# A change to a kernel

A Trainium2 kernel in Tile. Each change is traced through the code before it is run; then its result is given, and at the end why.

## The inputs

From the reference program:

~~~python
kernel_name = 'mk_macaron_d2_jaxref_r8_055f7f'
~~~

The reference program's inputs, by name, type and shape:

~~~text
L0_attn_x: float32 [4, 512, 128]
L0_attn_w_qkv: float32 [128, 384]
L0_attn_w_proj: float32 [128, 128]
L0_attn_b_proj: float32 [128]
L0_ffn_g1: float32 [128]
L0_ffn_Wq: float32 [128, 128]
L0_ffn_Wdkv: float32 [128, 64]
L0_ffn_Wuk: float32 [64, 128]
L0_ffn_Wuv: float32 [64, 128]
L0_ffn_Wo: float32 [128, 128]
L0_ffn_g2: float32 [128]
L0_ffn_gate_w: float32 [128, 8]
L0_ffn_w1: float32 [8, 128, 256]
L0_ffn_w2: float32 [8, 256, 128]
L1_attn_ln1_g: float32 [4, 128]
L1_attn_ln1_b: float32 [4, 128]
L1_attn_Wq: float32 [4, 128, 256]
L1_attn_bq: float32 [4, 256]
L1_attn_Wk: float32 [4, 128, 256]
L1_attn_bk: float32 [4, 256]
L1_attn_w_g: float32 [4, 256, 1]
L1_attn_Wp: float32 [4, 256, 256]
L1_attn_bp: float32 [4, 256]
L1_attn_Wf: float32 [4, 256, 128]
L1_attn_bf: float32 [4, 128]
L1_attn_ln2_g: float32 [4, 128]
L1_attn_ln2_b: float32 [4, 128]
L1_attn_W1: float32 [4, 128, 512]
L1_attn_b1: float32 [4, 512]
L1_attn_W2: float32 [4, 512, 128]
L1_attn_b2: float32 [4, 128]
L1_ffn_Wr: float32 [8, 128]
L1_ffn_Wqkv: float32 [8, 128, 384]
L1_ffn_Wo: float32 [8, 128, 128]
~~~

## The kernel

This version passes the check below. Parts that the changes do not touch are left out, as marked.

~~~python
from contextlib import ExitStack, contextmanager
import concourse.bass as bass
import concourse.tile as tile
from concourse import mybir
from concourse._compat import with_exitstack
from concourse.masks import make_causal_mask, make_identity
F32 = mybir.dt.float32
BF16 = mybir.dt.bfloat16
AF = mybir.ActivationFunctionType
ALU = mybir.AluOpType
AX = mybir.AxisListType
P = 128
B = 4
NC = 4
T = NC * P
NG = 4
NH = 16
HD = P // NH
GAP, LAG = 8, 2
NE = 8
FH = 2
KSEL = T // 8
NPAIR = NE // 2
DEPTH = 4
NROT = 64
HROT = NROT // 2
AT_T, AT_G, YG = P + NROT, P + NROT + 1, P + NROT + 1 + NE
NEG = -1.0e30
ROW_BF, ROW_B2, ROW_N = 0, 128, 256
COL_G1, COL_B1, COL_G2, COL_B2, COL_BP, COL_BH, COL_BQK, COL_N = 0, 1, 2, 3, 4, 6, 10, 14
@with_exitstack
# ... lines 32 to 38 stand in the diff
        with ExitStack() as st:
            for name, n in split.items():
                psum[name] = st.enter_context(tc.tile_pool(name=f"ps_{name}", bufs=n, space=bass.MemoryType.PSUM))
            ring["of"] = list(split)[:1]
            yield
    def bank():
        name = ring["of"][ring["at"] % len(ring["of"])]
        ring["at"] += 1
        return psum[name].tile([P, T], F32, tag=name, name="bank")
    X = const.tile([P, B, NC, P], F32, name="X")
# ... lines 49 to 75 stand in the diff
    places = const.tile([P, T], F32, name="places")
# ... lines 77 to 84 stand in the diff
            out=before,
            in_=ones[:, 0 : NE * NE].rearrange("p (e f) -> p e f", f=NE),
            pattern=[[1, NE], [-1, NE]],
            compare_op=ALU.is_gt,
# ... lines 89 to 92 left out
        nc.gpsimd.iota(
            slots, pattern=[[1, KSEL]], base=1, channel_multiplier=0, allow_small_or_imprecise_dtypes=True
# ... lines 95 to 99 left out
        for r in range(NPAIR):
            for i in range(2):
                nc.gpsimd.memset(mine[i * KSEL : (i + 1) * KSEL, r, 2 * r + i : 2 * r + i + 1], 1.0)
    def in_turn(runs):
        t = 0
        while runs:
            for start, run in list(runs):
                if start <= t and next(run, 0) == 0:
                    runs.remove((start, run))
            t += 1
    last_root = [None]
    def rsqrt(src, n):
# ... lines 112 to 114 left out
    def moments(src):
        st = small.tile([P, NC, 6], F32, name="st")
# ... lines 117 to 122 left out
    def ln_stats(src, eps):
        mv = moments(src)
        v = small.tile([P, NC], F32, name="v")
        nc.gpsimd.tensor_scalar(v, mv[:, :, 1], eps, None, ALU.add)
        return mv, rsqrt(v, NC)
    def ln_apply(dst, src, stats):
        mv, r = stats
        for c in range(NC):
            nc.vector.tensor_scalar(
                dst[:, c, :], src[:, c, :], mv[:, c, 0:1], r[:, c : c + 1], ALU.subtract, ALU.mult
            )
    def layernorm(dst, src, eps):
        ln_apply(dst, src, ln_stats(src, eps))
    def rms_stats(src, eps):
        mv = moments(src)
        v = small.tile([P, NC], F32, name="v")
        nc.vector.tensor_tensor(v, mv[:, :, 0], mv[:, :, 0], ALU.mult)
        nc.vector.scalar_tensor_tensor(v, v, eps, mv[:, :, 1], ALU.add, ALU.add)
        return rsqrt(v, NC)
    def rms_apply(dst, src, r):
        for c in range(NC):
            nc.vector.tensor_scalar(dst[:, c, :], src[:, c, :], r[:, c : c + 1], None, ALU.mult)
    def transposed(src):
        ps = bank()
        for c in range(NC):
            nc.tensor.transpose(ps[:, c * P : (c + 1) * P], src[:, c, :], ident)
        return ps
    def by_chunk(ps):
# ... lines 151 to 179 stand in the diff
            for i in range(2):
                nc.vector.memset(qAs[i], 0.0)
                nc.vector.memset(kAs[i], 0.0)
                nc.sync.dma_start(kAs[i][HD : P : 32, :, :], ones[0:4, :].unsqueeze(1).to_broadcast([4, NG, T]))
            PER = NG * NC
            mixed = set()
            class Task:
                def __init__(self, part, b, k):
                    self.part, self.b, self.k = part, b, k
                    self.causal = part != "full"
                    i = k % 2
                    self.qA, self.kA, self.vA = qAs[i], kAs[i], vAs[i]
                    self.ready = False
                def prepare(self):
                    b = self.b
                    while self.part == "full" and (0, b) not in mixed:
                        yield
                    h = wp.tile([P, NC, P], F32, name="h", bufs=1)
                    hT = wp.tile([P, T], F32, name="hT", bufs=1)
                    s = ln_stats(X[:, b], 1e-5)
                    yield
                    if self.part == "full":
                        ln_apply(h, X[:, b], s)
                        nc.gpsimd.tensor_tensor(
                            X[:, b], X[:, b], late["a_bo"].unsqueeze(1).to_broadcast([P, NC, P]), op=ALU.add
# ... lines 205 to 209 left out
                    else:
# ... lines 211 to 219 left out
                        src = wp.tile([64, T], F32, name="cT", bufs=1)
# ... lines 221 to 242 left out
                def values(self):
# ... lines 244 to 253 left out
                    heads = pv.rearrange("p (u s d) -> p u s d", s=2, d=HD)
# ... lines 255 to 267 left out
                def divided(self, half, oU):
# ... lines 269 to 274 left out
                    nc.vector.tensor_tensor(
                        self.o.rearrange("p c (j u s d) -> p (c j) u s d", u=2, s=2, d=HD)[:, :, half],
                        both[:, :, :, 0, :],
                        r.unsqueeze(3).to_broadcast([P, NC * 4, 2, HD]),
                        ALU.mult,
                    )
                def finish(self, half, oU):
# ... lines 282 to 286 left out
                    oT = wp.tile([P, T], F32, name="oT", bufs=1)
                    nc.scalar.copy(oT, transposed(self.o))
                    yield
                    po = bank()
                    w = late["a_wo"] if self.part == "full" else f_wo
# ... lines 292 to 295 left out
                    dst = (X if self.part == "full" else Y)[:, self.b]
                    nc.vector.tensor_tensor(dst, by_chunk(po), dst, ALU.add)
                    if self.part != "full":
                        background.append(gates(self))
            now = [0]
            background, beside, waiting, mixing = [], [], [], []
            def step_background():
                while background and next(background[0], 0) == 0:
                    background.pop(0)
# ... lines 305 to 312 stand in the diff
            def attention(tasks, loads):
                units = [(t, g, i) for t in tasks for g in range(NG) for i in range(NC)]
                nm, es, acc, later = {}, {}, {}, []
                def rows(t, i):
                    return (i + 1) * P if t.causal else T
                def first(t, i):
                    kc = NC - 1 - i if t.causal else i
                    return (kc * P if t.causal else 0), kc
                def maxima(n, j):
                    t, g, i = units[n]
                    ps = psum["score"].tile([P, T], F32, tag="score", name="score")
# ... lines 324 to 333 left out
                def reduce_max(n, j, ps):
                    t, g, i = units[n]
                    w = rows(t, i)
                    if (t, g) not in nm:
                        nm[t, g] = small.tile([P, NC * 4], F32, name="nm")
# ... lines 339 to 356 left out
                    ps = psum[ring].tile([P, T], F32, tag=ring, name="key")
# ... lines 358 to 366 left out
                def exponent(n, j, ps):
                    q0, _ = first(units[n][0], units[n][2])
# ... lines 369 to 371 left out
                def mask(n, j):
                    q0, _ = first(units[n][0], units[n][2])
# ... lines 374 to 383 left out
                def products(n, part):
                    t, g, i = units[n]
                    q0, kc = first(t, i)
                    mid = q0 + max(256, (T - q0) // 2)
                    lo, hi = (q0, min(mid, T)) if part == 0 else (min(mid, T), T)
                    half = g // 2
                    if g % 2 == 0 and i == 0 and part == 0:
                        acc[t, half] = psum["acc"].tile([P, T], F32, tag="acc", name="acc")
                    if lo < hi:
                        for j in range(4):
                            nc.tensor.matmul(
                                acc[t, half][32 * j : 32 * j + 32, lo:hi],
                                lhsT=t.vA[:, kc, 4 * j + g, :],
                                rhs=es[n][:, j, lo:hi],
                                start=(g % 2 == 0 and i == 0 and part == 0),
                                stop=(g % 2 == 1 and i == NC - 1),
                                skip_group_check=True,
                            )
                    if part == 1:
                        es.pop(n)
                        if g % 2 == 1 and i == NC - 1:
                            oU = wp.tile([P, T], F32, name="oU")
                            nc.scalar.copy(oU, acc.pop((t, half)))
                            background.append(t.finish(half, oU))
                for n in range(len(units) + GAP + LAG):
# ... lines 409 to 412 left out
                    x = n - GAP if 0 <= n - GAP < len(units) else None
                    y = n - GAP - LAG if 0 <= n - GAP - LAG < len(units) else None
                    if n % PER == 1 and n // PER + 1 < len(tasks):
                        t = tasks[n // PER + 1]
# ... lines 417 to 426 stand in the diff
                            reduce_max(s, j, ps)
                        for j, ps in zip(xj, xp):
                            exponent(x, j, ps)
# ... lines 430 to 455 stand in the diff
                for c in range(NC):
                    nc.tensor.matmul(
                        pl[:, c * NE : (c + 1) * NE],
                        lhsT=tT[:, c * P : (c + 1) * P],
                        rhs=f_gate,
# ... lines 461 to 472 stand in the diff
                nc.gpsimd.tensor_tensor(
                    same.rearrange("p c e f -> p c (e f)"),
                    same.rearrange("p c e f -> p c (e f)"),
                    before.rearrange("p e f -> p (e f)").unsqueeze(1).to_broadcast([P, NC, NE * NE]),
# ... lines 477 to 515 stand in the diff
                        for f in range(FH):
                            nc.tensor.matmul(
                                py[:, i * P : (i + 1) * P],
                                lhsT=hids[e][:, f, c * P : (c + 1) * P],
                                rhs=late["f_w2"][:, e, f, :],
                                start=(f == 0),
                                stop=(f == FH - 1),
                            )
                    for i in range(2):
                        c = 2 * k + i
# ... lines 526 to 531 stand in the diff
                yield from hidden(0, 0)
                yield from hidden(0, 1)
                for e in range(NE):
                    for k in range(2):
                        if e + 1 < NE:
                            yield from hidden(e + 1, k)
                        yield from combine(e, k)
                nc.gpsimd.tensor_tensor(acc, acc, Y[:, b], op=ALU.add)
                nc.vector.scalar_tensor_tensor(X[:, b], acc, 0.5, X[:, b], ALU.mult, ALU.add)
                mixed.add((task.k // (2 * B), b))
            parts = ["latent", "full", "latent"]
            tasks = [Task(part, b, B * i + b) for i, part in enumerate(parts) for b in range(B)]
            for _ in tasks[0].prepare():
                pass
            with tc.issue_after(last_root[0]):
                for vA in vAs:
                    nc.gpsimd.memset(vA, 0.0)
# ... lines 549 to 620 stand in the diff
                        r = 2 * k + i
                        for c in range(NC):
# ... lines 623 to 643 stand in the diff
                        e = 2 * r + i
                        nc.tensor.matmul(
                            ps[i * KSEL : (i + 1) * KSEL, 0 : 3 * P],
                            lhsT=xg[:, e * KSEL : (e + 1) * KSEL],
                            rhs=late["m_wqkv"][:, e, :],
# ... lines 649 to 651 left out
                    both = ps[:, 0 : 2 * P].rearrange("p (k n) -> p k n", k=2)
                    halves = both[:, :, 0:NROT].rearrange("p k (h n) -> p k h n", h=2)
                    cos = xs[:, r, P : P + HROT].unsqueeze(1).unsqueeze(1).to_broadcast([P, 2, 2, HROT])
# ... lines 655 to 670 stand in the diff
                for r in range(NPAIR):
                    cols = slice(r * P, (r + 1) * P)
                    nc.tensor.matmul(pscore[:, cols], lhsT=qT[:, cols], rhs=kT[:, cols], start=True, stop=False)
                    nc.tensor.matmul(pscore[:, cols], lhsT=ident_h, rhs=paired, start=False, stop=True)
                nm = small.tile([P, NPAIR], F32, name="nmp")
# ... lines 676 to 682 stand in the diff
                        pscore[:, r * P : (r + 1) * P],
                        AF.Exp,
                        bias=nm[:, r : r + 1],
                        scale=P**-0.5,
                        accum_out=total[:, r : r + 1],
# ... lines 688 to 700 stand in the diff
                for r in range(NPAIR):
# ... lines 702 to 708 stand in the diff
                for e in range(NE):
                    r0 = (e % 2) * KSEL
                    nc.tensor.matmul(
                        pw[r0 : r0 + KSEL, (e // 2) * P : (e // 2 + 1) * P],
                        lhsT=av[:, e * KSEL : (e + 1) * KSEL],
                        rhs=late["m_wo"][:, e, :],
# ... lines 715 to 721 stand in the diff
                for c in range(NC):
                    for r in range(NPAIR):
                        nc.tensor.matmul(
                            po[:, c * P : (c + 1) * P],
                            lhsT=back[:, r, c * P : (c + 1) * P],
                            rhs=xp[:, r, :],
                            start=(r == 0),
                            stop=(r == NPAIR - 1),
                        )
# ... lines 731 to 740 stand in the diff
                in_=ident,
                pattern=[[0, P]],
                compare_op=ALU.is_ge,
                fill=-1.0,
                base=P - 2,
                channel_multiplier=-1,
            )
# ... lines 748 to 755 stand in the diff
                bqk = wp.tile([P, 2 * A], F32, name="bqk")
                nc.sync.dma_start(bqk, a["l_bqk"][i])
                wpT = wp.tile([P, 2, A], F32, name="wpT")
# ... lines 759 to 761 left out
                w1 = wp.tile([P, 4 * P], F32, name="w1")
                nc.sync.dma_start(w1, a["l_w1"][i])
                w2 = wp.tile([P, 4, P], F32, name="w2")
                nc.sync.dma_start(w2, a["l_w2"][i].rearrange("(h p) n -> p h n", p=P))
                for _ in range(3):
                    yield
                L = wp.tile([P, P], F32, name="L")
                nc.vector.tensor_scalar(
                    L[:, 0 : P - 1], fold[:, 0 : P - 1], cols[:, COL_G1 : COL_G1 + 1], None, ALU.mult
# ... lines 771 to 773 left out
                ps = bank()
# ... lines 775 to 792 left out
                wa = wp.tile([P, A + P + 1], F32, name="wa")
                nc.vector.tensor_tensor(wa[:, 0:A], ps[:, 0:A], bqk[:, 0:A], ALU.add)
                wk = wp.tile([P, A], F32, name="wk")
                nc.vector.tensor_tensor(wk, ps[:, A : 2 * A], bqk[:, A : 2 * A], ALU.add)
                yield
                ps = bank()
# ... lines 799 to 803 left out
                nc.scalar.copy(wT, by_chunk(ps))
                nc.vector.tensor_tensor(
                    wT[:, :, P - 1], wT[:, :, P - 1], cols[:, COL_BQK : COL_BQK + 4], ALU.add
                )
                yield
                ps = bank()
# ... lines 810 to 813 left out
                nc.vector.tensor_copy(wa[:, A : A + P + 1], ps[:, 0 : P + 1])
                yield
                ps = bank()
                for f in range(2):
                    nc.tensor.matmul(ps[:, 0:P], lhsT=ones[:, 0:P], rhs=bpw[:, f, :], start=(f == 0), stop=(f == 1))
# ... lines 819 to 829 stand in the diff
                    mv = moments(y)
                    v = small.tile([P, NC], F32, name="v")
                    nc.gpsimd.tensor_scalar(v, mv[:, :, 1], 1e-6, None, ALU.add)
                    r = rsqrt(v, NC)
                    yield
                    for c in range(NC):
                        nc.vector.tensor_scalar(
# ... lines 837 to 841 left out
                            ALU.mult,
                        )
                    nc.gpsimd.tensor_tensor(y, y, crow.unsqueeze(1).to_broadcast([P, NC, P]), op=ALU.add)
                    yield
                    hT = wp.tile([P, T], F32, name=f"hT{b}", bufs=1)
                    nc.scalar.copy(hT, transposed(h))
                    yield
                    ss = small.tile([P, NC, 2], F32, name="ss")
                    pq = wp.tile([P, NC, P + 1], F32, name="pq")
                    for c in range(NC):
                        lhsT = hT[:, c * P : (c + 1) * P]
                        pa, pb = bank(), bank()
                        nc.tensor.matmul(pa[:, 0 : A + P + 1], lhsT=lhsT, rhs=wa, start=True, stop=True)
                        nc.tensor.matmul(pb[:, 0:A], lhsT=lhsT, rhs=wk, start=True, stop=True)
# ... lines 856 to 935 left out
                    nc.scalar.activation(
# ... lines 937 to 939 left out
                        scale=cols[:, COL_G2 : COL_G2 + 1],
# ... lines 941 to 943 left out
                    hid = wp.tile([P, 4, T], F32, name="hid")
                    for f in range(4):
                        ps = bank()
                        nc.tensor.matmul(ps, lhsT=w1[:, f * P : (f + 1) * P], rhs=h2T, start=True, stop=True)
                        nc.scalar.activation(hid[:, f, :], ps, AF.Gelu, bias=cols[:, COL_BH + f : COL_BH + f + 1])
                        yield
                    pm = bank()
                    for c in range(NC):
                        for f in range(4):
                            nc.tensor.matmul(
                                pm[:, c * P : (c + 1) * P],
                                lhsT=hid[:, f, c * P : (c + 1) * P],
                                rhs=w2[:, f, :],
                                start=(f == 0),
                                stop=(f == 3),
                            )
                        if c % 2 == 1:
# ... lines 961 to 979 stand in the diff
        return np.asarray(inputs[name])
    d = {"x": get("L0_attn_x")}
    d["f_cols"] = np.stack([get("L0_ffn_g1"), get("L0_ffn_g2")], axis=1)
    d["f_wq"] = get("L0_ffn_Wq")
    d["f_wdkv"] = get("L0_ffn_Wdkv")
    d["f_wuk"] = get("L0_ffn_Wuk")
    d["f_wuv"] = get("L0_ffn_Wuv")
    d["f_wo"] = get("L0_ffn_Wo")
    d["f_gate"] = get("L0_ffn_gate_w")
    d["f_w1"] = get("L0_ffn_w1")
    d["f_w2"] = get("L0_ffn_w2")
    w = get("L0_attn_w_qkv")
    d["a_wq"] = w[:, 0:P]
    d["a_wk"] = w[:, P : 2 * P]
    d["a_wv"] = w[:, 2 * P : 3 * P]
    d["a_wo"] = get("L0_attn_w_proj")
    d["a_bo"] = get("L0_attn_b_proj")
    d["m_wr"] = get("L1_ffn_Wr").T
    d["m_wqkv"] = get("L1_ffn_Wqkv")
    half = NROT // 2
    d["m_wo"] = get("L1_ffn_Wo")
# ... lines 1001 to 1003 left out
    d["m_trig"] = np.concatenate([cos, sin, np.arange(T, dtype=f32)[:, None]], axis=1)
# ... lines 1005 to 1033 left out
~~~

## The check

Each version is built for the chip and then run in the instruction-level simulator with its race detector on. The run must end, and the outputs must be finite and agree with the reference within bounds. A version can fail by a data race, a semaphore race, a deadlock, NaN or inf, wrong values, a read of memory that it has not written, or a refusal by the build. The simulator fills memory that was never written with NaN and refuses most reads of bytes that still belong to an earlier tile. Tile gives a tile its slot at its first write; tiles of one tag take their slots in the order in which the code first writes them, while other ready work may be reordered; a deadlock over slots is found when the kernel is built.

## Change 1, to the kernel above

~~~diff
--- before.py
+++ after.py
@@ -32,7 +32,7 @@
 def tile_macaron(ctx: ExitStack, tc: tile.TileContext, a: dict, out: bass.AP):
     nc = tc.nc
     const = ctx.enter_context(tc.tile_pool(name="const", bufs=1))
-    small = ctx.enter_context(tc.tile_pool(name="small", bufs=4))
+    small = ctx.enter_context(tc.tile_pool(name="small", bufs=10))
     psum, ring = {}, {"of": [], "at": 0}
     @contextmanager
     def banks(**split):
@@ -49,27 +49,17 @@
     Y = const.tile([P, B, NC, P], F32, name="Y")
     for b in range(B):
         nc.sync.dma_start(X[:, b], a["x"][b].rearrange("(c p) d -> p c d", p=P))
-    def load(name, shape, src, eng=nc.scalar):
-        t = const.tile(shape, F32, name=f"sb_{name}")
-        eng.dma_start(t, src)
+    def load(name, shape, src, pool):
+        t = pool.tile(shape, F32, name=f"sb_{name}", bufs=1)
+        nc.scalar.dma_start(t, src)
         return t
-    f_cols = load("f_cols", [P, 2], a["f_cols"])
-    f_wdkv = load("f_wdkv", [P, 64], a["f_wdkv"])
-    f_wq = load("f_wq", [P, P], a["f_wq"])
-    f_wuk = load("f_wuk", [64, P], a["f_wuk"])
-    f_wuv = load("f_wuv", [64, P], a["f_wuv"])
-    f_wo = load("f_wo", [P, P], a["f_wo"])
-    f_gate = load("f_gate", [P, NE], a["f_gate"])
     ident = const.tile([P, P], F32, name="ident")
     make_identity(nc, ident)
     mhalf = const.tile([P, 8], F32, name="mhalf")
     nc.gpsimd.memset(mhalf, -0.5)
     ones = const.tile([P, T], F32, name="ones")
     nc.gpsimd.memset(ones, 1.0)
-    zeros = const.tile([4, T], F32, name="zeros")
-    nc.vector.memset(zeros, 0.0)
     ident_h = const.tile([P, P], BF16, name="ident_h")
-    causal = const.tile([P, T], F32, name="causal")
     paired = const.tile([P, P], BF16, name="paired")
     before = const.tile([P, NE, NE], F32, name="before")
     slots = const.tile([P, KSEL], F32, name="slots")
@@ -77,8 +67,6 @@
     mine = const.tile([P, NPAIR, NE], F32, name="mine")
     def constants():
         nc.gpsimd.tensor_copy(ident_h, ident)
-        nc.gpsimd.memset(causal, 0.0)
-        make_causal_mask(nc, causal[:, T - P : T], mask_val=NEG)
         make_causal_mask(nc, paired, mask_val=NEG)
         nc.gpsimd.memset(paired[KSEL:P, 0:KSEL], NEG)
         nc.gpsimd.affine_select(
@@ -151,29 +139,41 @@
         return ps.rearrange("p (c d) -> p c d", d=P)
     late = {}
     def load_late(names):
-        for name, shape, src in names:
-            t = const.tile(shape, F32, name=f"sb_{name}")
+        for name, shape, src, pool in names:
+            t = pool.tile(shape, F32, name=f"sb_{name}", bufs=1)
             tc.keep_in_program_order(nc.sync.dma_start(t, src))
             late[name] = t
-    mixture_loads = [
-        ("f_w1", [P, NE, FH * P], a["f_w1"].rearrange("e d f -> d e f")),
-        ("f_w2", [P, NE, FH, P], a["f_w2"].rearrange("e (h p) d -> p e h d", p=P)),
-    ]
-    full_loads = [(n, [P, P], a[n]) for n in ("a_wq", "a_wk", "a_wv", "a_wo")]
-    full_loads.append(("a_bo", [P, P], a["a_bo"].partition_broadcast(P)))
     second_loads = [
-        ("m_wr", [P, NE], a["m_wr"]),
-        ("m_wqkv", [P, NE, 3 * P], a["m_wqkv"].rearrange("e i j -> i e j")),
-        ("m_wo", [P, NE, P], a["m_wo"].rearrange("e j i -> j e i")),
-        ("l_cols", [P, DEPTH, COL_N], a["l_cols"]),
-        ("l_rows", [P, DEPTH, ROW_N], a["l_rows"].partition_broadcast(P)),
+        ("m_wr", [P, NE], a["m_wr"], const),
+        ("m_wqkv", [P, NE, 3 * P], a["m_wqkv"].rearrange("e i j -> i e j"), const),
+        ("m_wo", [P, NE, P], a["m_wo"].rearrange("e j i -> j e i"), const),
+        ("l_cols", [P, DEPTH, COL_N], a["l_cols"], const),
+        ("l_rows", [P, DEPTH, ROW_N], a["l_rows"].partition_broadcast(P), const),
     ]
     def first_layer():
         with (
             banks(mix=2, score=3, key=2, acc=1),
-            tc.tile_pool(name="wp", bufs=2) as wp,
-            tc.tile_pool(name="heads", bufs=1) as hp,
+            tc.tile_pool(name="mixture", bufs=2, side="right") as xp,
+            ExitStack() as until_mixed,
         ):
+            wp = until_mixed.enter_context(tc.tile_pool(name="wp", bufs=2, side="right"))
+            hp = until_mixed.enter_context(tc.tile_pool(name="heads", bufs=1, side="right"))
+            f_wq = load("f_wq", [P, P], a["f_wq"], wp)
+            f_wdkv = load("f_wdkv", [P, 64], a["f_wdkv"], wp)
+            f_wuk = load("f_wuk", [64, P], a["f_wuk"], wp)
+            f_wuv = load("f_wuv", [64, P], a["f_wuv"], wp)
+            f_wo = load("f_wo", [P, P], a["f_wo"], wp)
+            f_cols = load("f_cols", [P, 2], a["f_cols"], xp)
+            f_gate = load("f_gate", [P, NE], a["f_gate"], xp)
+            mixture_loads = [
+                ("f_w1", [P, NE, FH * P], a["f_w1"].rearrange("e d f -> d e f"), xp),
+                ("f_w2", [P, NE, FH, P], a["f_w2"].rearrange("e (h p) d -> p e h d", p=P), xp),
+            ]
+            full_loads = [(n, [P, P], a[n], wp) for n in ("a_wq", "a_wk", "a_wv", "a_wo")]
+            full_loads.append(("a_bo", [P, P], a["a_bo"].partition_broadcast(P), wp))
+            zeros = hp.tile([4, T], F32, name="zeros")
+            nc.vector.memset(zeros, 0.0)
+            causal = hp.tile([P, T], F32, name="causal")
             qAs = [hp.tile([P, NG, T], F32, name=f"qA{i}") for i in range(2)]
             kAs = [hp.tile([P, NG, T], F32, name=f"kA{i}") for i in range(2)]
             vAs = [hp.tile([P, NC, NH, 32], F32, name=f"vA{i}") for i in range(2)]
@@ -305,8 +305,8 @@
                 for run in list(beside):
                     if next(run, 0) == 0:
                         beside.remove(run)
-            def step_mixture():
-                if not mixing and waiting:
+            def step_mixture(early):
+                if not early and not mixing and waiting:
                     mixing.append(waiting.pop(0))
                 if mixing and next(mixing[0], 0) == 0:
                     mixing.pop()
@@ -417,10 +417,10 @@
                         background.append(t.prepare())
                         beside.append(t.place())
                     todo, later[:] = later[:], []
-                    mixed_in = bool(mixing or waiting)
                     for part in range(2):
+                        step_mixture(True)
                         sj, xj = (0, 1) if part == 0 else (2, 3), (2, 3) if part == 0 else (0, 1)
-                        ring = "mix" if part == 1 and not mixed_in else "key"
+                        ring = "mix" if part == 1 and not mixing else "key"
                         sp = [maxima(s, j) for j in sj] if s is not None else []
                         xp = [shifted(x, j, ring) for j in xj] if x is not None else []
                         for j, ps in zip(sj, sp):
@@ -430,26 +430,22 @@
                         if x is not None and units[x][0].causal:
                             mask(x, xj[0])
                         if y is not None:
-                            for k in range(2) if mixed_in and part == 0 else () if mixed_in else (part,):
-                                products(y, k)
+                            products(y, part)
                         if part == 0:
                             for f in todo:
                                 f()
-                        if part == 1 or not mixed_in or n % 2 == 0:
-                            step_background()
-                        if part == 1:
-                            for _ in range(2):
-                                step_mixture()
+                        step_background()
+                        step_mixture(False)
                     if s is not None and units[s][2] == NC - 1:
                         later.append(lambda t=units[s][0], g=units[s][1]: place_maxima(t, g))
             def gates(task):
                 b = task.b
                 s = rms_stats(Y[:, b], 1e-6)
                 yield
-                h = wp.tile([P, NC, P], F32, name="h", bufs=1)
+                h = xp.tile([P, NC, P], F32, name="h", bufs=1)
                 rms_apply(h, Y[:, b], s)
                 yield
-                tT = wp.tile([P, T], F32, name="tT")
+                tT = xp.tile([P, T], F32, name="tT")
                 nc.scalar.activation(tT, transposed(h), AF.Copy, scale=f_cols[:, 1:2])
                 yield
                 pl = bank()
@@ -461,12 +457,12 @@
                         start=True,
                         stop=True,
                     )
-                lg = wp.tile([P, NC, NE], F32, name="lg")
+                lg = xp.tile([P, NC, NE], F32, name="lg")
                 nc.vector.tensor_copy(lg, pl[:, 0 : NC * NE].rearrange("p (c e) -> p c e", e=NE))
                 mine = lg.unsqueeze(3).to_broadcast([P, NC, NE, NE])
                 theirs = lg.unsqueeze(2).to_broadcast([P, NC, NE, NE])
-                more = wp.tile([P, NC, NE, NE], F32, name="more", bufs=1)
-                same = wp.tile([P, NC, NE, NE], F32, name="same", bufs=1)
+                more = xp.tile([P, NC, NE, NE], F32, name="more", bufs=1)
+                same = xp.tile([P, NC, NE, NE], F32, name="same", bufs=1)
                 nc.vector.tensor_tensor(more, theirs, mine, ALU.is_gt)
                 nc.vector.tensor_tensor(same, theirs, mine, ALU.is_equal)
                 yield
@@ -477,39 +473,40 @@
                     op=ALU.mult,
                 )
                 nc.gpsimd.tensor_tensor(more, more, same, op=ALU.add)
-                top = wp.tile([P, NC], F32, name="top")
+                top = xp.tile([P, NC], F32, name="top")
                 nc.vector.tensor_reduce(top, lg, axis=AX.X, op=ALU.max)
                 nc.vector.tensor_tensor(lg, lg, top.unsqueeze(2).to_broadcast([P, NC, NE]), ALU.subtract)
                 yield
-                rank = wp.tile([P, NC, NE], F32, name="rank")
+                rank = xp.tile([P, NC, NE], F32, name="rank")
                 nc.vector.tensor_reduce(rank, more, axis=AX.X, op=ALU.add)
-                ex = wp.tile([P, NC, NE], F32, name="ex")
+                ex = xp.tile([P, NC, NE], F32, name="ex")
                 nc.scalar.activation(ex, lg, AF.Exp)
                 waiting.append(experts(task, tT, rank, ex))
             def experts(task, tT, rank, ex):
                 b = task.b
-                comb = wp.tile([P, NC, NE], F32, name="comb")
+                comb = xp.tile([P, NC, NE], F32, name="comb")
                 nc.vector.scalar_tensor_tensor(comb, rank, 1.5, ex, ALU.is_lt, ALU.mult)
-                s = wp.tile([P, NC], F32, name="s")
+                s = xp.tile([P, NC], F32, name="s")
                 nc.vector.tensor_reduce(s, comb, axis=AX.X, op=ALU.add)
                 nc.vector.tensor_scalar(s, s, 2.0, None, ALU.mult)
-                rs = wp.tile([P, NC], F32, name="rs")
+                rs = xp.tile([P, NC], F32, name="rs")
                 nc.vector.reciprocal(rs, s)
                 nc.vector.tensor_tensor(comb, comb, rs.unsqueeze(2).to_broadcast([P, NC, NE]), ALU.mult)
-                acc = wp.tile([P, NC, P], F32, name="sum")
+                acc = xp.tile([P, NC, P], F32, name="sum")
                 hids, yes = {}, {}
                 def hidden(e, f):
                     if f == 0:
-                        hids[e] = wp.tile([P, FH, T], F32, name="hid")
+                        hids[e] = xp.tile([P, FH, T], F32, name="hid")
                     ph = bank()
                     nc.tensor.matmul(ph, lhsT=late["f_w1"][:, e, f * P : (f + 1) * P], rhs=tT, start=True, stop=True)
-                    th = wp.tile([P, T], F32, name="th")
+                    th = xp.tile([P, T], F32, name="th")
                     nc.scalar.activation(th, ph, AF.Tanh, scale=0.5)
+                    yield
                     nc.vector.scalar_tensor_tensor(hids[e][:, f, :], th, 1.0, ph, ALU.add, ALU.mult)
                     yield
                 def combine(e, k):
                     if k == 0:
-                        yes[e] = acc if e == 0 else wp.tile([P, NC, P], F32, name="ye")
+                        yes[e] = acc if e == 0 else xp.tile([P, NC, P], F32, name="ye")
                     py = bank()
                     for i in range(2):
                         c = 2 * k + i
@@ -526,6 +523,7 @@
                         nc.scalar.activation(
                             yes[e][:, c, :], py[:, i * P : (i + 1) * P], AF.Copy, scale=comb[:, c, e : e + 1]
                         )
+                    yield
                     if k == 1 and e > 0:
                         nc.gpsimd.tensor_tensor(acc, acc, yes[e], op=ALU.add)
                     yield
@@ -549,72 +547,110 @@
                     split = vA.rearrange("p c (u s) k -> p (c u) s k", s=2)
                     for i in range(2):
                         nc.gpsimd.memset(split[:, :, i, 16 * i + HD : 16 * i + 2 * HD], 1.0)
+                nc.gpsimd.memset(causal, 0.0)
+                make_causal_mask(nc, causal[:, T - P : T], mask_val=NEG)
                 constants()
             for g in range(NG):
                 tasks[0].spread(g, nc.scalar)
             tasks[0].values()
             attention(tasks, {0: mixture_loads, PER: full_loads, 2 * PER: second_loads})
+            while background or beside:
+                step_mixture(True)
+                step_background()
+                step_mixture(False)
+            until_mixed.close()
             ring["of"] = ["mix", "key", "score"]
-            while background or beside or waiting or mixing:
-                step_background()
-                step_mixture()
-    def chosen_attention():
-        with tc.tile_pool(name="moa", bufs=2) as wp, tc.tile_pool(name="top", bufs=1) as tp:
-            m_yg = [tp.tile([P, NC, YG], F32, name=f"m_yg{b}") for b in range(B)]
+            top["pool"] = ctx.enter_context(tc.tile_pool(name="top", bufs=1))
+            picked = {}
+            first = choose(list(range(B - 1)), picked)
+            while waiting or mixing:
+                step_mixture(True)
+                step_mixture(False)
+                if all((1, b) in mixed for b in range(B - 1)):
+                    next(first, 0)
+            for _ in first:
+                pass
+            return picked
+    top = {}
+    def choose(batches, picked):
+        tp = top["pool"]
+        n = NE * len(batches)
+        sg = tp.tile([P, NC, B * NE], F32, name="gates")[:, :, 0:n]
+        lg = tp.tile([P, NC, B * NE], F32, name="lgs")[:, :, 0:n]
+        ygs = []
+        for i, b in enumerate(batches):
+            yg = tp.tile([P, NC, YG], F32, name="yg", bufs=B)
+            ygs.append(yg)
+            nc.sync.dma_start(yg[:, :, P:AT_G], a["m_trig"].rearrange("(c p) j -> p c j", p=P))
+            s = ln_stats(X[:, b], 1e-5)
+            yield
+            ln_apply(yg[:, :, 0:P], X[:, b], s)
+            yield
+            yT = tp.tile([P, T], F32, name="yT")
+            nc.scalar.copy(yT, transposed(yg[:, :, 0:P]))
+            yield
             pl = bank()
-            for b in range(B):
-                yg = m_yg[b]
-                nc.sync.dma_start(yg[:, :, P:AT_G], a["m_trig"].rearrange("(c p) j -> p c j", p=P))
-                layernorm(yg[:, :, 0:P], X[:, b], 1e-5)
-                yT = wp.tile([P, T], F32, name="yT")
-                nc.scalar.copy(yT, transposed(yg[:, :, 0:P]))
+            for c in range(NC):
+                nc.tensor.matmul(
+                    pl[:, c * NE : (c + 1) * NE], lhsT=yT[:, c * P : (c + 1) * P], rhs=late["m_wr"], start=True, stop=True
+                )
+            nc.vector.tensor_copy(
+                lg[:, :, i * NE : (i + 1) * NE], pl[:, 0 : NC * NE].rearrange("p (c e) -> p c e", e=NE)
+            )
+            yield
+        ez = tp.tile([P, NC, B * NE], F32, name="ez")[:, :, 0:n]
+        nc.scalar.activation(ez, lg, AF.Abs)
+        nc.scalar.activation(ez, ez, AF.Exp, scale=-1.0)
+        nc.vector.scalar_tensor_tensor(sg, lg, 0.0, ez, ALU.is_ge, ALU.max)
+        nc.vector.tensor_scalar(ez, ez, 1.0, None, ALU.add)
+        nc.vector.reciprocal(ez, ez)
+        nc.vector.tensor_tensor(sg, sg, ez, ALU.mult)
+        yield
+        pr = bank()
+        for c in range(NC):
+            nc.tensor.transpose(pr[0:n, c * P : (c + 1) * P], sg[:, c, :], ident)
+        left = tp.tile([B * NE, T], F32, name="left", bufs=3)[0:n]
+        nc.vector.tensor_copy(left, pr[0:n, :])
+        for i, yg in enumerate(ygs):
+            nc.gpsimd.tensor_copy(yg[:, :, AT_G : AT_G + NE], sg[:, :, i * NE : (i + 1) * NE])
+        yield
+        for i in range(KSEL // 8):
+            m8 = tp.tile([B * NE, 8], F32, name="m8", bufs=2)[0:n]
+            nc.vector.max(m8, left)
+            nxt = tp.tile([B * NE, T], F32, name="left", bufs=3)[0:n]
+            nc.vector.match_replace(out=nxt, in_to_replace=m8, in_values=left, imm_value=-1.0)
+            left = nxt
+            if i % 2 == 1:
+                yield
+        sel = tp.tile([B * NE, T], F32, name="left", bufs=3)[0:n]
+        nc.vector.tensor_scalar(sel, left, 0.0, None, ALU.is_lt)
+        slot = tp.tile([B * NE, T], F32, name="left", bufs=3)[0:n]
+        nc.vector.tensor_tensor_scan(slot, ones[0:n, :], sel, 0.0, ALU.mult, ALU.add)
+        nc.vector.tensor_tensor(slot, slot, sel, ALU.mult)
+        yield
+        pt = bank()
+        for c in range(NC):
+            nc.tensor.transpose(pt[:, c * n : (c + 1) * n], slot[:, c * P : (c + 1) * P], ident[0:n, 0:n])
+        byt = tp.tile([P, NC, B * NE], F32, name="byt", bufs=2)[:, :, 0:n]
+        nc.vector.tensor_copy(byt, pt[:, 0 : NC * n].rearrange("p (c r) -> p c r", c=NC))
+        for i, b in enumerate(batches):
+            picked[b] = ygs[i], byt[:, :, i * NE : (i + 1) * NE]
+    def second_layer(first):
+        with (
+            banks(one=8),
+            tc.tile_pool(name="moa", bufs=1) as mp,
+            tc.tile_pool(name="add", bufs=2) as wp,
+            tc.tile_pool(name="one", bufs=1) as hp,
+        ):
+            def heads(b, yg, byt):
+                pick = mp.tile([P, NC, NE, KSEL], F32, name="pick")
                 for c in range(NC):
-                    at = c * 32 + b * NE
-                    nc.tensor.matmul(
-                        pl[:, at : at + NE], lhsT=yT[:, c * P : (c + 1) * P], rhs=late["m_wr"], start=True, stop=True
-                    )
-            n = NC * 32
-            ez = tp.tile([P, n], F32, name="ez")
-            nc.scalar.activation(ez, pl[:, 0:n], AF.Abs)
-            nc.scalar.activation(ez, ez, AF.Exp, scale=-1.0)
-            gates = tp.tile([P, NC, 32], F32, name="gates")
-            flat = gates.rearrange("p c r -> p (c r)")
-            nc.vector.scalar_tensor_tensor(flat, pl[:, 0:n], 0.0, ez, ALU.is_ge, ALU.max)
-            nc.vector.tensor_scalar(ez, ez, 1.0, None, ALU.add)
-            nc.vector.reciprocal(ez, ez)
-            nc.vector.tensor_tensor(flat, flat, ez, ALU.mult)
-            pr = bank()
-            for c in range(NC):
-                nc.tensor.transpose(pr[0:32, c * P : (c + 1) * P], gates[:, c, :], ident)
-            left = tp.tile([32, T], F32, name="sg")
-            nc.vector.tensor_copy(left, pr[0:32, :])
-            for b in range(B):
-                nc.gpsimd.tensor_copy(m_yg[b][:, :, AT_G : AT_G + NE], gates[:, :, b * NE : (b + 1) * NE])
-            for i in range(KSEL // 8):
-                m8 = tp.tile([32, 8], F32, name="m8", bufs=2)
-                nc.vector.max(m8, left)
-                nxt = tp.tile([32, T], F32, name="left", bufs=2)
-                nc.vector.match_replace(out=nxt, in_to_replace=m8, in_values=left, imm_value=-1.0)
-                left = nxt
-            sel = tp.tile([32, T], F32, name="sel")
-            nc.vector.tensor_scalar(sel, left, 0.0, None, ALU.is_lt)
-            slot = tp.tile([32, T], F32, name="slot")
-            nc.vector.tensor_tensor_scan(slot, ones[0:32, :], sel, 0.0, ALU.mult, ALU.add)
-            nc.vector.tensor_tensor(slot, slot, sel, ALU.mult)
-            pt = bank()
-            for c in range(NC):
-                nc.tensor.transpose(pt[:, c * 32 : (c + 1) * 32], slot[:, c * P : (c + 1) * P], ident[0:32, 0:32])
-            byt = tp.tile([P, NC, 32], F32, name="byt")
-            nc.vector.tensor_copy(byt, pt[:, 0:n].rearrange("p (c r) -> p c r", c=NC))
-            def stream(b):
-                pick = wp.tile([P, NC, NE, KSEL], F32, name="pick")
-                for c in range(NC):
-                    at = byt[:, c, b * NE : (b + 1) * NE].unsqueeze(2).to_broadcast([P, NE, KSEL])
+                    at = byt[:, c, :].unsqueeze(2).to_broadcast([P, NE, KSEL])
                     nc.vector.tensor_tensor(
                         pick[:, c], at, slots.unsqueeze(1).to_broadcast([P, NE, KSEL]), ALU.is_equal
                     )
                 yield
-                xs = wp.tile([P, NPAIR, YG], F32, name="xs")
+                xs = mp.tile([P, NPAIR, YG], F32, name="xs", bufs=2)
                 for k in range(2):
                     ps = bank().rearrange("p (i n) -> p i n", i=2)
                     for i in range(2):
@@ -623,21 +659,21 @@
                             nc.tensor.matmul(
                                 ps[:, i, 0:YG],
                                 lhsT=pick[:, c, 2 * r : 2 * r + 2, :].rearrange("p e s -> p (e s)"),
-                                rhs=m_yg[b][:, c, :],
+                                rhs=yg[:, c, :],
                                 start=(c == 0),
                                 stop=(c == NC - 1),
                             )
                     (nc.scalar.copy if k else nc.vector.tensor_copy)(xs[:, 2 * k : 2 * k + 2, :], ps[:, :, 0:YG])
                     yield
-                xg = wp.tile([P, T], F32, name="xg")
+                xg = mp.tile([P, T], F32, name="xg")
                 nc.scalar.copy(xg, transposed(xs[:, :, 0:P]))
                 own = small.tile([P, NPAIR, NE], F32, name="own")
                 nc.gpsimd.tensor_tensor(own, xs[:, :, AT_G : AT_G + NE], mine, op=ALU.mult)
                 gate = small.tile([P, NPAIR], F32, name="gate")
                 nc.vector.tensor_reduce(gate, own, axis=AX.X, op=ALU.add)
                 yield
-                qk = wp.tile([P, NPAIR, 2, P], F32, name="qk")
-                v = wp.tile([P, NPAIR, P], F32, name="v")
+                qk = mp.tile([P, NPAIR, 2, P], F32, name="qk")
+                v = mp.tile([P, NPAIR, P], F32, name="v", bufs=2)
                 for r in range(NPAIR):
                     ps = bank()
                     for i in range(2):
@@ -655,16 +691,16 @@
                     sin = xs[:, r, P + HROT : P + NROT].unsqueeze(1).to_broadcast([P, 2, HROT])
                     turned = qk[:, r, :, 0:NROT].rearrange("p k (h n) -> p k h n", h=2)
                     nc.vector.tensor_tensor(turned, halves, cos, ALU.mult)
-                    other = wp.tile([P, 2, 2, HROT], F32, name="other")
+                    other = mp.tile([P, 2, 2, HROT], F32, name="other", bufs=2)
                     nc.vector.scalar_tensor_tensor(other[:, :, 0, :], halves[:, :, 1, :], -1.0, sin, ALU.mult, ALU.mult)
                     nc.vector.tensor_tensor(other[:, :, 1, :], halves[:, :, 0, :], sin, ALU.mult)
                     nc.scalar.copy(qk[:, r, :, NROT:P], both[:, :, NROT:P])
                     nc.scalar.copy(v[:, r, :], ps[:, 2 * P : 3 * P])
                     nc.gpsimd.tensor_tensor(turned, turned, other, op=ALU.add)
                     yield
-                qT = wp.tile([P, T], F32, name="qT")
+                qT = mp.tile([P, T], F32, name="qT")
                 nc.scalar.copy(qT, transposed(qk[:, :, 0, :]))
-                kT = wp.tile([P, T], F32, name="kT")
+                kT = mp.tile([P, T], F32, name="kT")
                 nc.vector.tensor_copy(kT, transposed(qk[:, :, 1, :]))
                 yield
                 pscore = bank()
@@ -676,7 +712,7 @@
                 nc.vector.tensor_reduce(nm, by_chunk(pscore), axis=AX.X, op=ALU.max, negate=True)
                 nc.vector.tensor_scalar(nm, nm, P**-0.5, None, ALU.mult)
                 total = small.tile([P, NPAIR], F32, name="totalp")
-                e_ = wp.tile([P, NPAIR, P], F32, name="e_")
+                e_ = mp.tile([P, NPAIR, P], F32, name="e_")
                 for r in range(NPAIR):
                     nc.scalar.activation(
                         e_[:, r, :],
@@ -688,13 +724,13 @@
                     )
                 rt = small.tile([P, NPAIR], F32, name="rtp")
                 nc.vector.reciprocal(rt, total)
-                back = wp.tile([P, NPAIR, T], F32, name="back")
+                back = mp.tile([P, NPAIR, T], F32, name="back")
                 for r in range(NPAIR):
                     nc.vector.tensor_scalar(
                         back[:, r, :], places, xs[:, r, AT_T : AT_T + 1], gate[:, r : r + 1], ALU.is_equal, ALU.mult
                     )
                 yield
-                eT = wp.tile([P, NPAIR, P], F32, name="eT")
+                eT = mp.tile([P, NPAIR, P], F32, name="eT")
                 nc.vector.tensor_copy(eT, by_chunk(transposed(e_)))
                 yield
                 pav = bank()
@@ -702,7 +738,7 @@
                     nc.tensor.matmul(
                         pav[:, r * P : (r + 1) * P], lhsT=v[:, r, :], rhs=eT[:, r, :], start=True, stop=True
                     )
-                av = wp.tile([P, T], F32, name="av")
+                av = mp.tile([P, T], F32, name="av")
                 nc.scalar.copy(av, pav)
                 yield
                 pw = bank()
@@ -715,7 +751,7 @@
                         start=True,
                         stop=True,
                     )
-                xp = wp.tile([P, NPAIR, P], F32, name="xp")
+                xp = mp.tile([P, NPAIR, P], F32, name="xp")
                 nc.vector.tensor_tensor(xp, by_chunk(pw), rt.unsqueeze(2).to_broadcast([P, NPAIR, P]), ALU.mult)
                 yield
                 po = bank()
@@ -731,10 +767,7 @@
                     if c % 2 == 1:
                         yield
                 nc.vector.scalar_tensor_tensor(X[:, b], by_chunk(po), 0.5, X[:, b], ALU.mult, ALU.add)
-            in_turn([(4 * b, stream(b)) for b in range(B)])
-    def additive_attention():
-        A = 2 * P
-        with tc.tile_pool(name="add", bufs=2) as wp, tc.tile_pool(name="one", bufs=1) as hp:
+            A = 2 * P
             fold = hp.tile([P, P], F32, name="fold")
             nc.gpsimd.affine_select(
                 out=fold,
@@ -748,8 +781,10 @@
             hs = [hp.tile([P, NC, P], F32, name=f"hs{b}") for b in range(B)]
             for b in range(B):
                 nc.gpsimd.memset(hs[b][:, :, P - 1 : P], 1.0)
-            ready = {}
+            ready, entered = {}, [-1] * B
             def weights(i):
+                while i > 1 and min(entered) < i - 1:
+                    yield
                 cols = late["l_cols"][:, i, :]
                 wqk = wp.tile([P, 2 * A], F32, name="wqk")
                 nc.sync.dma_start(wqk, a["l_wqk"][i])
@@ -819,11 +854,14 @@
                 crow = wp.tile([P, P], F32, name="crow")
                 nc.vector.tensor_tensor(crow, ps[:, 0:P], late["l_rows"][:, i, ROW_BF : ROW_BF + P], ALU.add)
                 ready[i] = wa, wk, wT, wpf, crow, w1, w2
-            def stream(b):
+            def additive(b):
                 layernorm(Y[:, b], X[:, b], 1e-5)
                 y = Y[:, b]
                 h = hs[b]
                 for i in range(DEPTH):
+                    while i not in ready:
+                        yield
+                    entered[b] = i
                     wa, wk, wT, wpf, crow, w1, w2 = ready[i]
                     cols = late["l_cols"][:, i, :]
                     yield
@@ -961,19 +999,29 @@
                             yield
                     nc.vector.tensor_tensor(y, by_chunk(pm), y, ALU.add)
                 nc.gpsimd.tensor_tensor(X[:, b], X[:, b], y, op=ALU.add)
-            for _ in weights(0):
-                pass
             STEPS = 23
-            runs = [(STEPS // B * b, stream(b)) for b in range(B)]
-            runs += [(STEPS * (i - 1) + 15, weights(i)) for i in range(1, DEPTH)]
-            in_turn(runs)
-    first_layer()
-    with banks(one=8):
-        chosen_attention()
-        additive_attention()
-        chosen_attention()
-    for b in range(B):
-        nc.sync.dma_start(out[b].rearrange("(c p) d -> p c d", p=P), X[:, b])
+            slots_of = [first, {}]
+            done = set()
+            def life(b):
+                for k in range(2):
+                    while b not in slots_of[k]:
+                        yield
+                    if b < B - 1:
+                        for _ in range(b * (STEPS // B if k == 0 else 4)):
+                            yield
+                    yield from heads(b, *slots_of[k][b])
+                    if k == 0:
+                        yield from additive(b)
+                        done.add(b)
+                nc.sync.dma_start(out[b].rearrange("(c p) d -> p c d", p=P), X[:, b])
+            def slots_when_done(batches):
+                while not done.issuperset(batches):
+                    yield
+                yield from choose(batches, slots_of[1])
+            runs = [choose([B - 1], slots_of[0])] + [weights(i) for i in range(DEPTH)] + [life(b) for b in range(B)]
+            runs += [slots_when_done(list(range(B - 1))), slots_when_done([B - 1])]
+            in_turn([(0, r) for r in runs])
+    second_layer(first_layer())
 def _layout(np, inputs):
     f32 = np.float32
     def get(name):
~~~

### Trace

1. The hunks, in order.
   - `small` goes from 4 to 10 slots per tag.
   - Weights leave `const` for a pool argument, and `zeros` and `causal` move to `hp`.
   - `first_layer` opens `xp` ("mixture"), then `wp` and `hp`, all on the right side.
   - `step_mixture(early)` is called twice per part, and the `mixed_in` logic is reduced to `mixing`.
   - `gates` and `experts` take their tiles from `xp`, with extra yields in `hidden` and `combine`.
   - At the end `until_mixed.close()` runs and the pool `top` opens. `choose` handles batches 0..2 beside the remaining mixtures.
   - `second_layer` joins the two attentions. `heads` uses `mp` ("moa") with `bufs=1`, except `xs`, `v` and `other` with 2. PSUM is `banks(one=8)`.
   - `weights` waits on `entered`. `life(b)`, `slots_when_done` and `choose([B - 1])` all run in `in_turn` from tick 0.

2. Names. Does `xp = [shifted(...)]` in `attention` hide the pool `xp`? It is local to `attention`, while `gates` and `experts` are siblings that read the pool of `first_layer`. The tile `xp` in `heads` is also local. Closed.

3. Lifetimes across `until_mixed.close()`. The later experts read `late["f_w1"]`, `late["f_w2"]`, `tT`, `rank` and `ex`, all in `xp`, which is still open. The readers of `f_wo`, `causal` and `zeros` belong to attention or background work, and `while background or beside` drains that first. Pools close in the order `hp`, `wp`, with `xp` beneath. `top` grows on the left. Closed.

4. Mixture pace. `experts` now has 32 yields from `hidden` and 32 from `combine`. A trip of `n` gives four mixture steps, so one expert run takes a little over 16 trips. A latent task arrives every PER = 16 trips. `tT` has 2 slots. When gates(2) writes its `tT` (n near 62), experts(0) ended near 49 and experts(1) is running. That leaves a slot. The prepare of full task 0 begins at n = 49, close to the end of experts(0), and its spin ends because mixture steps do not depend on background. Closed.

5. `ph` held over a yield. Its last reader, `scalar_tensor_tensor`, needs only `th` and a `hid` slot. Nothing later in the mix tag is needed for it, so the slot frees. Closed.

6. Operands of `choose`. For batches 0..2, n = 24, so `pr[0:24]`, `left` on 24 partitions and `ident[0:24, 0:24]` agree. `pt` uses NC * 24 = 96 columns. `sg`, `lg` and `ez` are written in columns 0:n before they are read. `yg` columns P:AT_G come by DMA, 0:P from `ln_apply`, and AT_G:YG from the gpsimd copy, which covers all 201 columns. `yg` has 4 slots and four batches per round. The second round starts with `done.issuperset(...)`, after heads of those batches have read the old ones. Closed.

7. Space. The second layer adds `top` (about 24 KiB) and `mp` (about 46 KiB) beside `add` and `one`, while about 25 KiB leave `const`. Many tiles of `add` are in left-out lines, so no total can be formed.

8. Ticks of the second layer. `in_turn` steps all runs once per tick, in list order: choose([3]), four weights, life(0..3), then the rest. `choose([3])`:
   - t0 stats, t1 apply, t2 `yT`, t3 `lg`, t4 sigmoid, t5 `pr`.
   - KSEL // 8 = 8 rounds yield at i = 1, 3, 5, 7, which is t6 to t9.
   - t10 `sel` and `slot`. At t11 it writes `byt` and sets `picked[3]`, then ends.

   life(b) for b < 3 first yields b * (23 // 4) = 5b times, so heads(0), heads(1), heads(2) start at t0, t5, t10. life(3) is excluded by `if b < B - 1:` and starts heads as soon as `3 in slots_of[0]`, at t11 in its turn. So heads(3) trails heads(2) by one tick, not five.

9. Ticks inside `heads`, counted from its start: 0 `pick`; 1, 2 the two `xs` halves; 3 `xg`; 4..7 the four `r` trips reading `xg`; 8 `qT`, `kT`; 9 scores and `back`; 10 `eT`; 11 `av`; 12 `xp`; 13, 14 `po`. At a distance of five, `qk` (4..8) is free for the next at 9, and `back` (9..14) at 14, after the earlier stream's turn. The single slots fit the spacing of 5. The question is whether they fit a spacing of 1.

10. `pick`, 1 slot. heads(2) writes at t10 and reads at t11, t12. heads(3) writes at t11 and must wait for the t12 matmuls. Those fill a `one` bank first written at t12 in the turn of life(2), before life(3) writes a bank at t12. No cycle.

11. `xs`, 2 slots. xs(3) at t12 needs xs(1) released, whose last read is `back` of heads(1) at t14. The banks of heads(1) up to t14 (`qT`, `kT`, `pscore`) come before the first bank of life(3) that depends on xs(3), the transpose at t14. No cycle here either.

12. `xg`, 1 slot (`xg = mp.tile([P, T], F32, name="xg")` in a pool of `bufs=1`).
    - t13: heads(2) writes xg(2). Its readers are `lhsT=xg[:, e * KSEL : (e + 1) * KSEL]` at t14, t15, t16, t17.
    - t14: heads(3) has `nc.scalar.copy(xg, transposed(...))`. The copy needs the slot, so it waits for the t17 matmuls of heads(2).
    - t15: life(2) takes its bank for r = 1. Then life(3) takes its bank for r = 0, whose first write is the matmul that reads xg(3).
    - t16: life(2) takes its bank for r = 2, and at t17 for r = 3, both tag `one`.

13. Can the scheduler pass the t16 matmul ahead? Ready work of other kinds may move, but tiles of one tag are first written in code order. The bank of life(2) at t16 comes after the bank of life(3) at t15 in tag `one`. `ring["of"]` holds only `one` here, since `banks` sets `list(split)[:1]`. The eight slots do not help, as order is the constraint and not the count. The cycle is:
    - xg(3) waits for the release of xg(2);
    - that release waits for the r = 2 and r = 3 matmuls of heads(2);
    - their banks wait for the first write of the t15 bank of life(3);
    - that write reads xg(3).

14. Does any slack break it? Had heads(3) started one to three ticks away from t11 but still less than four behind heads(2), an `xg` read of heads(2) would still fall after its first `xg` matmul. A gap of 4 puts xg(3) after the r = 3 trip, the gap that batches 0 to 2 have in the second round (`4` per batch). The count in step 8 gives 1. `qk`, also one slot, is shared too closely in the same way: heads(2) uses it t14..t18 and heads(3) first writes it at t15.

15. Other places. `entered` in `weights`: `min(entered) < i - 1` holds `weights(2)` until all batches enter layer 1, and `ready[0]` and `ready[1]` do not depend on it. This Python loop ends. The final DMA of `X[:, b]` follows the last write of that life. Neither adds a fault.

16. Weighing. The cycle through `xg` and the `one` tag is fixed by code order, so it holds on every schedule and is found when the kernel is built. No race or wrong value was found ahead of it. A refusal for space stays possible because its total cannot be formed. The forecast is a deadlock over slots at build, with heads(3) one tick behind heads(2).

Verdict before the run: it deadlocks (chance of passing: 7 in 100).

### Result

The version deadlocked.

~~~text
DeadlockException: Deadlock detected!
Tile w1_13104 (needed by I-13105, InstDMACopy from kernel.py::798) is waiting for a slot of tag 'w1' (without tag= or offset=, a tile's tag is its name) of pool 'add' (bufs=2); all of that tag's slots are held by w1_11369, w1_11381.
Tile w2_13106 (needed by I-13107, InstDMACopy from kernel.py::800) is waiting for a slot of tag 'w2' (without tag= or offset=, a tile's tag is its name) of pool 'add' (bufs=2); all of that tag's slots are held by w2_11371, w2_11383.
Tile back_12101 (needed by I-12102, InstTensorScalarPtr from kernel.py::729) is waiting for a slot of tag 'back' (without tag= or offset=, a tile's tag is its name) of pool 'moa' (bufs=1); all of that tag's slots are held by back_11869.
Tile xg_11886 (needed by I-11892, InstTensorCopy from kernel.py::669) is waiting for a slot of tag 'xg' (without tag= or offset=, a tile's tag is its name) of pool 'moa' (bufs=1); all of that tag's slots are held by xg_11820.
If the tiles on a line above must be live at the same time, raise bufs= for their tag or give some of them another tag.
  line 1078, in kernel: with tile.TileContext(nc) as tc:
~~~

## Trying a fix

Steps 12 and 13 found this fault: `xg_11886` waits for the single slot of `moa` held by `xg_11820`, and `back_12101` likewise waits for `back_11869`. Heads(3) needs spacing in both rounds; the overlapping second `choose` calls must not share one `lgs` slot.

~~~diff
--- before.py
+++ after.py
@@ -577,5 +577,5 @@
         n = NE * len(batches)
         sg = tp.tile([P, NC, B * NE], F32, name="gates")[:, :, 0:n]
-        lg = tp.tile([P, NC, B * NE], F32, name="lgs")[:, :, 0:n]
+        lg = tp.tile([P, NC, B * NE], F32, name="lgs", bufs=2)[:, :, 0:n]
         ygs = []
         for i, b in enumerate(batches):
@@ -1005,9 +1005,10 @@
             def life(b):
                 for k in range(2):
+                    while 0 not in slots_of[k]:
+                        yield
+                    for _ in range(b * (STEPS // B if k == 0 else 4)):
+                        yield
                     while b not in slots_of[k]:
                         yield
-                    if b < B - 1:
-                        for _ in range(b * (STEPS // B if k == 0 else 4)):
-                            yield
                     yield from heads(b, *slots_of[k][b])
                     if k == 0:
~~~

Heads now start at t0, t5, t10 and t15, and four ticks apart in round two, so each `xg` follows the last read of the one before. In round two `choose([3])` likely trails the other by five ticks: its `ez` comes first but would wait through `lgs` for the other's `ez`. A second `lgs` slot costs 512 bytes per partition and cuts that cycle. The left-out yields and tags of `additive` and the unknown space total remain the risk; a pass is more likely than not. Chance of passing: 77 in 100.

The patched version passed the check.

The run confirms that the build now orders the kernel and the check passes; the patched version was not run on a chip. The patch cures the fault: `xg` and `back` keep one slot, and only the early start of batch 3 is given up. The try names the `back` wait beside the `xg` wait, but it is a consequence and not a second cycle: by the ticks, `back_11869` belongs to `heads(1)` at t14 and `back_12101` to `heads(2)` at t19. The last reads of the former are matmuls at t18 and t19, before the turn of `life(2)`, and their banks stand behind the stalled bank of t15. The second `lgs` slot and the round-two offset were not run alone, so their need is unproven. The five-tick trail there assumes that the left-out yields keep the spacing.

## Why change 1 failed

Tiles of one tag are first written in code order, by the check's rule, so spare `one` banks cannot open the cycle. Before the change the streams started by `in_turn([(4 * b, stream(b)) for b in range(B)])`, batch 3 included, and their pool had `bufs=2`. The change exempted batch 3 from the stagger in the same edit that cut the pool's default to one slot; only `xs`, `v` and `other` kept two.

On a chip. The build stops while the instructions are being ordered, so no program exists and nothing reaches a chip.

The trace in hindsight. Steps 8, 12 and 13 decided it and hold on a recount. Step 14 is false for a gap of 3: `heads(3)` would take its first bank that reads `xg` in the same tick as the r = 3 bank of `heads(2)`, but in a later turn, so no `xg` read of `heads(2)` would follow it. Gaps of 1 and 2 close the cycle, and the actual gap is 1. Step 4's "near 49" and "near 62" are estimates, not counts. Step 7 could form no total; the result shows that space did not stop this build first, and the patched version fits. The `qk` overlap of step 14 is real in the ticks; the first bank of `heads(3)` whose first write reads its `qk` comes at 19, after the `qk` transposes of `heads(2)` at 18, so bank order alone closes no cycle through `qk`, but the shared tag `other` needs the same check. The five-tick gap of the patched version removes that overlap. Step 15 did not count the second round, where `choose` runs for two groups of batches at once and its single-slot tiles deserve the same count.

To carry over. When interleaved streams share single-slot tiles and one ordered PSUM tag, compute each stream's actual start tick in every round, including any stream exempt from the stagger. Then check, turn by turn, each read of a single-slot tile that itself waits for a bank of that tag: it must take that bank before the next stream takes one whose first write depends on the slot. A later read that waits for no such bank closes no cycle through that tag; other shared tags need the same check, as `lgs` and `ez` did.
